# A change to a kernel

A Trainium2 kernel in raw Bass. Each change is traced through the code before it is run; then its result is given, and at the end why.

## The inputs

From the reference program:

~~~python
kernel_name = 'mk_gnn_preln_d1_gnn_r8_46fd88'
~~~

The reference program's inputs, by name, type and shape:

~~~text
x: float32 [12500, 160]
src: int32 [412500]
dst: int32 [412500]
edge_attr_10: float32 [412500, 10]
edge_attr_4: float32 [412500, 4]
node_vec1: float32 [12500, 1]
L0_gnn_W_si0: float32 [64, 64]
L0_gnn_W_si1: float32 [32, 32]
L0_gnn_W_l1_0: float32 [64, 64]
L0_gnn_W_l1_1: float32 [32, 32]
L0_gnn_W_l2_00: float32 [64, 64]
L0_gnn_W_l2_10: float32 [32, 64]
L0_gnn_W_l2_01: float32 [64, 32]
L0_gnn_W_l2_11: float32 [32, 32]
L0_gnn_W_fc1: float32 [10, 100]
L0_gnn_W_fc2: float32 [100, 192]
~~~

## The kernel

This version passes the check below. Parts that the changes do not touch are left out, as marked.

~~~python
import numpy as np
import concourse.bass as bass
from concourse import mybir
# ... lines 4 to 23 stand in the diff
    ALU = mybir.AluOpType
    ACT = mybir.ActivationFunctionType
# ... lines 26 to 45 stand in the diff
            return ctx.enter_context(nc.sbuf_tensor(name, shape, dt))
        def pb(name):
            return ctx.enter_context(nc.psum_tensor(name, [128, 512], f32))
        def sem(name):
            return ctx.enter_context(nc.semaphore(name))
# ... lines 51 to 62 stand in the diff
        w2 = sb("w2", [100, 192])
        pw = sb("pw", [128, 5, C])
        psc = sb("psc", [128, 5, C])
        st = sb("st", [128, NT, 6])
        mv = sb("mv", [128, NT, 2])
        nm = sb("nm", [128, NT])
        rs = sb("rs", [128, NT])
        nb = sb("nb", [128, NT])
        ar = sb("ar", [128, NT])
        tq = sb("tq", [128, 3, NT])
        hn = sb("hn", [128, 3, C])
        hp = sb("hp", [128, 2, C])
        hta = sb("hta", [128, 2, 256])
# ... lines 76 to 102 stand in the diff
        s_x = [sem(f"s_x{c}") for c in range(NLC)]
        s_w = sem("s_w")
        s_w1 = sem("s_w1")
        s_i = sem("s_i")
        s_b = sem("s_b")
# ... lines 108 to 113 stand in the diff
        s_ar = sem("s_ar")
        s_hn = sem("s_hn")
# ... lines 116 to 123 left out
        s_zero = sem("s_zero")
        s_pad = sem("s_pad")
        s_fl = sem("s_fl")
        s_ext = sem("s_ext")
        s_fs = sem("s_fs")
        chain = [0]
        def link(ins):
            chain[0] += 1
            ins.then_inc(s_dv, 1)
            V.wait_ge(s_dv, chain[0])
        xv = a["xp"].rearrange("(j p) c -> p j c", p=128)
# ... lines 135 to 149 stand in the diff
            AC.dma_start(t_, a[n_]).then_inc(s_w, 16)
# ... lines 151 to 157 stand in the diff
        V.memset(ones[:, :], 1.0).then_inc(s_one, 1)
        V.wait_ge(s_w, NW)
        V.tensor_scalar(bla[:, 0:64], bla[:, 0:64], 0.125, None, ALU.mult)
        V.tensor_scalar(bla[:, 64:128], bla[:, 64:128], C32, None, ALU.mult)
        V.tensor_scalar(blb[:, :], blb[:, :], C32, None, ALU.mult).then_inc(s_pw, 1)
        def stats(c):
# ... lines 164 to 166 left out
            link(m)
# ... lines 168 to 170 left out
            V.tensor_scalar(nm[:, c * LC:(c + 1) * LC], mv[:, c * LC:(c + 1) * LC, 0], -1.0, None,
                            ALU.mult).then_inc(s_nm, 1)
            if c % 2:
                k = slice((c // 2) * BC, (c // 2 + 1) * BC)
                V.tensor_scalar(tq[:, 0, k], mv[:, k, 1], EPS, None, ALU.add).then_inc(s_var, 1)
        def deviations(c):
# ... lines 177 to 184 left out
            V.tensor_tensor(ar[:, k], av[:, k], rs[:, k], ALU.mult).then_inc(s_ar, 1)
        def root(c):
            k = slice(c * BC, (c + 1) * BC)
            AC.wait_ge(s_var, c + 1)
            AC.activation(tq[:, 1, k], tq[:, 0, k], ACT.Sqrt).then_inc(s_sq, 1)
        third, others = [list(range(2, NT, 3)), [j for j in range(NT) if j % 3 != 2]]
        def centre(j):
            k = (j - 2) // 3 if j % 3 == 2 else others.index(j)
            if j % 3 == 2:
                PL.wait_ge(s_nm, j // LC + 1)
                if k >= 2:
                    PL.wait_ge(s_tp, third[k - 2] + 1)
                PL.tensor_scalar(hp[:, k % 2, :], x[:, j, :], mv[:, j, 0:1], 0.0, ALU.subtract,
                                 ALU.max).then_inc(s_hp, 1)
            else:
                AC.wait_ge(s_nm, j // LC + 1)
                if k >= 3:
                    AC.wait_ge(s_tp, others[k - 3] + 1)
                AC.activation(hn[:, k % 3, :], x[:, j, :], ACT.Relu, bias=nm[:, j:j + 1]).then_inc(s_hn, 1)
        def row_out(j):
            c, jj = divmod(j, LC)
            if j % BC == 0:
                AC.wait_ge(s_ar, j // BC + 1)
            AC.wait_ge(s_lp, j + 1)
            if jj == 0 and c >= 2:
                AC.wait_ge(s_T[c % 2], 16 * (c // 2))
            AC.activation(ls[:, c % 2, jj, :], bank[4 + j % 4][:, 0:C], ACT.Copy,
                          scale=ar[:, j:j + 1]).then_inc(s_lv, 1)
        def narrow(i):
            AC.wait_ge(s_tp, 2 * i + 2)
            if i >= 2:
                AC.wait_ge(s_lp, 2 * i - 2)
            AC.activation(htb[:, i % 2, :], bank[2 + i % 2][0:32, 0:256], ACT.Copy).then_inc(s_hb[i % 2], 1)
        def wide(i):
# ... lines 219 to 221 left out
            V.tensor_copy(hta[:, i % 2, :], bank[i % 2][:, 0:256]).then_inc(s_ha, 1)
        def turn(j):
# ... lines 224 to 234 left out
            PE.transpose(bank[2 + i % 2][0:32, o * 128:o * 128 + 128], h[:, 128:160],
                         ident[:, :]).then_inc(s_tp, 1)
        def lin(j):
# ... lines 238 to 243 left out
            PE.matmul(ov[:, 0:128], hta[:, i % 2, o * 128:o * 128 + 128], bla[:, :], start=True, stop=False,
                      skip_group_check=True)
            PE.matmul(ov[:, 128:160], htb[:, i % 2, o * 128:o * 128 + 128], blb[:, :], start=False, stop=True,
                      skip_group_check=True).then_inc(s_lp, 1)
# ... lines 248 to 250 left out
        for j in range(NT + 3):
# ... lines 252 to 255 left out
            if j == 2 * FP + 4:
                PE.wait_ge(s_fl, 1)
                PE.wait_ge(s_one, 1)
                PE.matmul(bank[2][32:33, 0:1], vio[:, 8:9], ones[:, :], start=True, stop=True,
                          skip_group_check=True).then_inc(s_fl, 1)
        LAG = 6
        AC.wait_ge(s_w, NW)
        root(0)
        for j in range(NT + LAG):
            if j < NT and j % BC == BC - 3 and j + 3 < NT:
                root(j // BC + 1)
            if j < NT:
                centre(j)
            if j >= 3 and j % 2 and (j - 3) // 2 < NT // 2:
                narrow((j - 3) // 2)
            if j >= LAG:
                row_out(j - LAG)
            if j == 2 * FP + 5:
# ... lines 274 to 325 stand in the diff
        nst, ndv = 2, 1
        pieces = test()
        for i in range(NT // 2):
# ... lines 329 to 339 left out
            if i == FP - 1:
                for _ in pieces:
                    pass
        tv = T.rearrange("(j p) c -> p j c", p=128)
        for c in range(NLC):
            SP.wait_ge(s_lv, (c + 1) * LC)
# ... lines 346 to 352 stand in the diff
        PE.wait_ge(s_lv, NT)
# ... lines 354 to 359 stand in the diff
        s_v5 = sem("s_v5")
# ... lines 361 to 387 stand in the diff
        def keep_four(j):
            AC.wait_ge(s_t4, j + 1)
            AC.activation(zt[:, 0:4, :], bank[7][:, :].rearrange("p (q n) -> p q n", q=4), ACT.Copy).then_inc(s_v4, 1)
        def turn_last(j):
            PE.wait_ge(s_v4, j + 1)
            PE.transpose(bank[7][0:96, 0:128], zz[:, j % 2, 512:ZW], ident[:, :]).then_inc(s_t5, 1)
        def keep_last(j):
            AC.wait_ge(s_t5, j + 1)
            AC.activation(zt[0:96, 4, :], bank[7][0:96, 0:128], ACT.Copy).then_inc(s_v5, 1)
        def second(j):
            PE.wait_ge(s_v5, j + 1)
            for q in range(5):
                n = 128 if q < 4 else 96
                m = PE.matmul(bank[7][:, 0:C], zt[0:n, q, :], pw[0:n, q, :], start=q == 0, stop=q == 4)
            m.then_inc(s_zo, 1)
        def residual(j):
            V.wait_ge(s_zo, j + 1)
            if j >= 2:
                V.wait_ge(s_st[j % 2], 16 * (j // 2))
            V.scalar_tensor_tensor(os[:, j % 2, :], bank[7][:, 0:C], av[:, j:j + 1], x[:, j, :], ALU.mult,
                                   ALU.add).then_inc(s_res, 1)
# ... lines 409 to 425 stand in the diff
        def table_there():
            PL.wait_ge(s_T[0], 16 * ((NLC + 1) // 2))
            PL.wait_ge(s_T[1], 16 * (NLC // 2))
# ... lines 429 to 435 stand in the diff
            s_wp = sem("s_wp")
            s_p = sem("s_p")
            s_oh = sem("s_oh")
# ... lines 439 to 466 stand in the diff
                if c >= 2:
                    SP.wait_ge(s_S, (c - 1) * EC)
# ... lines 469 to 481 stand in the diff
            if NEC > 1:
                load_e4(1)
            load_ea(3)
# ... lines 485 to 514 stand in the diff
                evac_sum(g)
                relu(g + 2)
# ... lines 517 to 524 stand in the diff
                if gg == 0:
# ... lines 526 to 545 stand in the diff
                    m = V.tensor_tensor(
                        p[:, :, s, 64:160].rearrange("p t (d c) -> p t d c", d=3),
                        w[:, :, 128 + 32 * s:160 + 32 * s].unsqueeze(2).to_broadcast([128, nt, 3, 32]),
                        y[:, :, 64:160].rearrange("p t (d c) -> p t d c", d=3), ALU.mult)
                m.then_inc(s_p, 1)
            V.wait_ge(s_lv, NT)
            V.tensor_copy(steps, iota[:, :]).then_inc(s_ip, 1)
# ... lines 553 to 632 stand in the diff
            f_ld = sem("f_ld")
            f_pe = sem("f_pe")
# ... lines 635 to 639 left out
            f_ix = sem("f_ix")
# ... lines 641 to 647 left out
            low = sb("low", [128, 128])
            one = sb("one", [128, 2], i32)
            ef = sb("ef", [128, 4])
            df = sb("df", [128, 3])
            ix = sb("ix", [128, 2, 4], i32)
# ... lines 653 to 656 left out
            SP.dma_start(A.rearrange("(p j) k c -> p j (k c)", p=128),
                         flat_zt[:, 0:4 * C].unsqueeze(1).to_broadcast([128, NT, 4 * C])).then_inc(f_0, 16)
            SP.dma_start(tri[:, :], a["tri"]).then_inc(f_0, 16)
# ... lines 660 to 662 left out
            with nc.Fori(0, NG * G) as i:
# ... lines 664 to 666 left out
                SP.dma_start(ea[0:10, 0, 0:128], a["ea_t"][:, bass.ds(e0, 128)]).then_inc(f_ld, 16)
                SP.dma_start(one[:, 0:1], a["src_f"][bass.ds(e0, 128), :]).then_inc(f_ld, 16)
                SP.dma_start(one[:, 1:2], a["dst_f"][bass.ds(e0, 128), :]).then_inc(f_ld, 16)
                SP.dma_start(row[:, :], a["dst_r"][:, bass.ds(e0, 128)].to_broadcast([128, 128])).then_inc(f_ld, 16)
                SP.dma_start(ef[:, :], a["e4_f"][bass.ds(e0, 128), :]).then_inc(f_ld, 16)
                for e in (PE, PL, V):
                    e.wait_ge(f_ld, 80)
                PL.indirect_dma_start(out=Y[:, 0, 0, :], out_offset=None, in_=T,
                                      in_offset=bass.IndirectOffsetOnAxis(ap=one[:, 0:1], axis=0)).then_inc(f_g, 16)
                PE.matmul(bank[0][0:100, 0:128], w1s[0:10, :], ea[0:10, 0, 0:128], start=True, stop=True).then_inc(f_pe, 1)
                AC.wait_ge(f_pe, 1)
                AC.activation(hs[:, 0, 0:128], bank[0][0:100, 0:128], ACT.Relu, scale=REL).then_inc(f_ac, 1)
                PE.wait_ge(f_ac, 1)
                PE.matmul(bank[2][:, 0:192], hs[:, 0, 0:128], w2[:, :], start=True, stop=True).then_inc(f_pe, 1)
# ... lines 681 to 685 left out
                flink(V.tensor_copy(df[:, 0:1], one[:, 1:2]))
                flink(V.tensor_scalar(sel[:, :], row[:, :], df[:, 0:1], None, ALU.is_equal))
                flink(V.tensor_tensor(low[:, :], sel[:, :], tri[:, :], ALU.mult))
                flink(V.tensor_reduce(df[:, 1:2], low[:, :], AX.X, ALU.max))
# ... lines 690 to 697 stand in the diff
                                          in_offset=bass.IndirectOffsetOnAxis(ap=ix[:, 0, k:k + 1], axis=0)
                                          ).then_inc(f_c, 16)
                V.wait_ge(f_g, once)
                V.wait_ge(f_pe, 2)
                for q in range(2):
                    V.tensor_tensor(P[:, 0, 0, q * C:q * C + 64], bank[2][:, 64 * q:64 * q + 64], Y[:, 0, 0, 0:64],
                                    ALU.mult)
                    m = V.tensor_tensor(
                        P[:, 0, 0, q * C + 64:(q + 1) * C].rearrange("p (d c) -> p d c", d=3),
# ... lines 707 to 709 left out
                for k in range(4):
                    q = min(k, 1)
                    V.tensor_scalar(M[:, k, :], P[:, 0, 0, q * C:(q + 1) * C], ef[:, k:k + 1], None,
                                    ALU.mult).then_inc(f_m, 1)
# ... lines 714 to 719 left out
                for q in range(2):
                    V.tensor_tensor(new[:, 2 * q:2 * q + 2, :], cur[:, 2 * q:2 * q + 2, :],
                                    bank[4 + q][:, 0:2 * C].rearrange("p (k c) -> p k c", k=2), ALU.add).then_inc(f_n, 1)
                PL.wait_ge(f_n, 2)
                for k in range(4):
                    PL.indirect_dma_start(out=A4, out_offset=bass.IndirectOffsetOnAxis(ap=ix[:, 1, k:k + 1], axis=0),
                                          in_=new[:, k, :], in_offset=None, bounds_check=NP * 4 - 1,
                                          oob_is_err=False).then_inc(f_s, 16)
                PL.wait_ge(f_s, four).then_inc(f_r, 1)
                nc.all_engine_barrier()
# ... lines 730 to 736 stand in the diff
    f = np.float32
    perm = np.concatenate([np.arange(64)] + [64 + np.arange(32) * 3 + d for d in range(3)])
    xp = np.zeros((NP, C), f)
    xp[:n_nodes] = v["x"][:, perm]
    avec = np.zeros((NP, 1), f)
    avec[:n_nodes] = v["node_vec1"]
    src = np.zeros(EP, np.int32)
    src[:n_edges] = v["src"]
    dst = np.full(EP, n_nodes - 1, np.int32)
    dst[:n_edges] = v["dst"]
    e4 = np.zeros((EP, 4), f)
    e4[:n_edges] = v["edge_attr_4"]
    ea = np.zeros((10, EP), f)
    ea[:, :n_edges] = v["edge_attr_10"].T
    w1s = np.zeros((48, 100), f)
# ... lines 752 to 763 stand in the diff
    bla[96:128, 96:128] = v["L0_gnn_W_l1_1"]
    pw = np.zeros((5 * 128, C), f)
    psc = np.zeros((5 * 128, C), f)
    k = 0.25 * 0.5 / np.sqrt(96.0)
    psc[160:] = k
    psc[0:64] = 1.0 / 8.0
    psc[64:160] = 1.0 / np.sqrt(32.0)
    pw[0:64, 0:64] = v["L0_gnn_W_si0"]
    pw[160:224, 0:64] = v["L0_gnn_W_l2_00"]
    for d in range(3):
# ... lines 774 to 801 stand in the diff
           for k, w in arrays.items()}
    aps["out"] = nc.dram_tensor("out", [plan(n_nodes, n_edges)[0] * 128, C], mybir.dt.float32,
                                kind="ExternalOutput").ap()
    build(nc, aps, n_nodes, n_edges)
def lay_back(out, n_nodes):
    back = np.concatenate([np.arange(64), (64 + np.arange(96).reshape(3, 32).T).reshape(-1)])
    return np.ascontiguousarray(out[:n_nodes][:, back])
# ... lines 809 to 817 left out
~~~

## The check

Each version is built for the chip and then run in the instruction-level simulator with its race detector on. The run must end, and the outputs must be finite and agree with the reference within bounds. A version can fail by a data race, a semaphore race, a deadlock, NaN or inf, wrong values, a read of memory that it has not written, or a refusal by the build. The simulator fills memory that was never written with NaN and refuses most reads of bytes that still belong to an earlier tile.

## Change 1, to the kernel above

~~~diff
--- before.py
+++ after.py
@@ -4,20 +4,22 @@
 from contextlib import ExitStack
 NODES, EDGES = 12500, 412500
 C = 160
-G = 6
-WIN = 32
+G = 4
+WIN = 8
 GE = G * 128
+SPAN = 80
 def plan(n_nodes, n_edges):
     nt = -(-n_nodes // 128)
     nt = -(-nt // 14) * 14
     ng = -(-n_edges // GE)
     return nt, ng
-def ready_from(n_nodes, n_edges):
+def reach(n_nodes, n_edges):
+    nt, ng = plan(n_nodes, n_edges)
     out = []
-    for j in range(plan(n_nodes, n_edges)[0]):
+    for j in range(nt):
         p = min(128 * (j + 1) / n_nodes, 1.0)
-        g = -(-n_edges * 128 * (j + 1) // (n_nodes * GE)) + 2 + int(np.ceil(16 * np.sqrt(p * (1 - p))))
-        out.append(max(g, out[-1] + 3) if out else g)
+        end = int(np.ceil(p * n_edges / 128 + 9 * np.sqrt(n_edges * p * (1 - p)) / 128)) + 2
+        out.append(max(min(end, G * ng), min(SPAN, G * ng)))
     return out
 def build(nc, a, n_nodes, n_edges):
     f32, i32, f32r = mybir.dt.float32, mybir.dt.int32, mybir.dt.float32r
@@ -26,20 +28,25 @@
     AX = mybir.AxisListType
     NT, NG = plan(n_nodes, n_edges)
     NP = NT * 128
-    NB = 4
+    NB = 6
     LC = 7
     NCUT = min(4, NG)
     BC = 14
-    EC = 8
+    EC = 12
     NEC = -(-NG // EC)
     REL = float(np.sqrt(2.0) / np.sqrt(10.0) / 10.0)
     C32 = float(1.0 / np.sqrt(32.0))
     EPS = 1e-5
     ZW = 608
     LAST = -(-n_edges // 128) - (NG - 1) * G
-    ready = ready_from(n_nodes, n_edges)
+    ends = reach(n_nodes, n_edges)
+    ready = [-(-e // G) for e in ends]
+    NCH = SPAN // 16
+    ROWS = max(NG * G, SPAN) * WIN
+    KB = -(-NG * G // 128)
     T = nc.dram_tensor("l_table", [NP, C], f32).ap()
     A = nc.dram_tensor("s_sums", [NP, 4, C], f32).ap()
+    B = nc.dram_tensor("s_tiles", [(ROWS + 1) * 8 * C], f32).ap()
     ctx = ExitStack()
     with ctx:
         def sb(name, shape, dt=f32):
@@ -51,12 +58,12 @@
         x = sb("x", [128, NT, C])
         src = sb("src", [128, NG * G], i32)
         rel = sb("rel", [128, NG, G])
-        bas = sb("bas", [128, 2, NG], i32)
-        dlt = sb("dlt", [128, NG])
+        pos = sb("pos", [128, NT, NCH])
+        bound = sb("bound", [128, 3, KB], i32)
         av = sb("av", [128, NT])
         ident = sb("ident", [128, 128])
-        dmat = sb("dmat", [128, 4])
-        iota = sb("iota", [128, WIN])
+        iota = sb("iota", [128, 128])
+        step8 = sb("step8", [128, 1])
         bla = sb("bla", [128, 128])
         blb = sb("blb", [32, 32])
         w1s = sb("w1s", [48, 100])
@@ -76,27 +83,29 @@
         htb = sb("htb", [32, 2, 256])
         ls = sb("ls", [128, 2, LC, C])
         vio = sb("vio", [128, 10])
-        ext = sb("ext", [128, 3, NCUT])
+        ext = sb("ext", [128, 2, NCUT])
+        gap = sb("gap", [128, 2, KB])
         ones = sb("ones", [128, 1])
         flag = sb("flag", [1, 1])
-        NY, NQ, NS = NB * G * C, 2 * G * 2 * C, 2 * G * 128
+        NY, NQ, NS = NB * G * C, 2 * G * 2 * C, 2 * G * 4 * WIN
         R = sb("R", [128, max(NY + NQ + NS, 2 * NG * G)])
         Y = R[:, 0:NY].rearrange("p (b t c) -> p b t c", b=NB, t=G)
         P = R[:, NY:NY + NQ].rearrange("p (b t c) -> p b t c", b=2, t=G)
         S = R[:, NY + NQ:NY + NQ + NS].rearrange("p (b t c) -> p b t c", b=2, t=G)
         dsti = R[:, 0:NG * G].bitcast(i32).rearrange("p (g t) -> p g t", t=G)
-        after = R[:, NG * G:2 * NG * G].rearrange("p (g t) -> p g t", t=G)
-        Cm = sb("Cm", [128, 2, 4])
+        bas = R[:, NG * G:2 * NG * G].bitcast(i32).rearrange("p (g t) -> p g t", t=G)
         ea = sb("ea", [48, 3, GE])
         e4 = sb("e4", [128, 2, EC, G, 4])
-        hs = sb("hs", [100, 2, GE])
-        E = sb("E", [128, 3, C])
+        hs = sb("hs", [100, 4, GE])
+        E = sb("E", [128, 3, 2 * C])
+        Z = sb("Z", [128, 2, NCH, 4 * 112])
+        D = sb("D", [128, 2, NCH, 128])
         zz = sb("zz", [128, 2, ZW])
         zt = sb("zt", [128, 5, 128])
         os = sb("os", [128, 2, C])
         bank = [pb(f"bank{i}") for i in range(8)]
-        steps = bank[4][:, 0:WIN]
-        oh = bank[4][:, WIN:WIN + 2 * G * WIN].rearrange("p (b t n) -> p b t n", b=2, t=G)
+        steps = bank[4][:, 0:128]
+        oh = bank[4][:, 128:128 + 2 * G * WIN].rearrange("p (b t n) -> p b t n", b=2, t=G)
         V, PE, AC, SP, PL = nc.vector, nc.tensor, nc.scalar, nc.sync, nc.gpsimd
         NLC = NT // LC
         NBC = NT // BC
@@ -108,6 +117,7 @@
         s_d = sem("s_d")
         s_dv = sem("s_dv")
         s_pw = sem("s_pw")
+        s_pos = sem("s_pos")
         s_nm = sem("s_nm")
         s_var = sem("s_var")
         s_sq = sem("s_sq")
@@ -135,15 +145,19 @@
         for c in range(NLC):
             SP.dma_start(x[:, c * LC:(c + 1) * LC, :], xv[:, c * LC:(c + 1) * LC, :]).then_inc(s_x[c], 16)
             if c == 1:
-                SP.dma_start(bas[:, :, :], a["bases"].unsqueeze(0).to_broadcast([128, 2, NG])).then_inc(s_b, 16)
+                SP.dma_start(bas[:, :, :], a["bases"].rearrange("o (g t) -> o g t", t=G).to_broadcast([128, NG, G])
+                             ).then_inc(s_b, 16)
+                SP.dma_start(bound[:, :, :], a["bound"]).then_inc(s_b, 16)
+                SP.dma_start(pos[:, :, :].bitcast(i32), a["pos"]).then_inc(s_b, 16)
                 SP.dma_start(dsti[:, :, :], a["dst_t"].rearrange("p (g t) -> p g t", t=G)).then_inc(s_d, 16)
         SP.dma_start(src[:, :], a["src_t"]).then_inc(s_i, 16)
-        SP.wait_ge(s_zero, 1)
         flat_zt = zt[:, :, :].rearrange("p q n -> p (q n)")
         NPAD = 0
-        for r in range(n_nodes, NP, 128):
-            n = min(128, NP - r)
-            SP.dma_start(A[r:r + n, :, :].rearrange("n k c -> n (k c)"), flat_zt[0:n, 0:4 * C]).then_inc(s_pad, 16)
+        for r in range(NG * G * WIN, ROWS, 128):
+            n = min(128, ROWS - r)
+            SP.wait_ge(s_zero, 1)
+            SP.dma_start(B[r * 8 * C:(r + n) * 8 * C].rearrange("(n q c) -> n q c", q=2, c=4 * C),
+                         flat_zt[0:n, 0:4 * C].unsqueeze(1).to_broadcast([n, 2, 4 * C])).then_inc(s_pad, 16)
             NPAD += 16
         NW = 0
         for t_, n_ in ((ident[:, :], "ident"), (bla[:, :], "bla"), (blb[:, :], "blb"), (av[:, :], "avec")):
@@ -151,7 +165,7 @@
             NW += 16
         NW1 = 0
         for t_, n_ in ((w1s[:, :], "w1s"), (w2[:, :], "w2"), (pw[:, :, :], "pw"), (psc[:, :, :], "psc"),
-                       (dmat[:, :], "dmat"), (iota[:, :], "iota")):
+                       (step8[:, :], "step8"), (iota[:, :], "iota")):
             PL.dma_start(t_, a[n_]).then_inc(s_w1, 16)
             NW1 += 16
         V.memset(zt[:, :, :], 0.0).then_inc(s_zero, 1)
@@ -274,52 +288,32 @@
                 AC.wait_ge(s_fl, 2)
                 AC.activation(flag[0:1, 0:1], bank[2][32:33, 0:1], ACT.Copy).then_inc(s_fs, 1)
         def test():
-            V.wait_ge(s_b, 16)
-            V.tensor_copy(dlt[:, 0:1], bas[:, 0, 0:1])
-            link(V.tensor_tensor(dlt[:, 1:NG], bas[:, 0, 1:NG], bas[:, 0, 0:NG - 1], ALU.subtract))
-            V.tensor_reduce(vio[:, 2:3], dlt[:, :], AX.X, ALU.max)
-            V.tensor_reduce(vio[:, 3:4], dlt[:, :], AX.X, ALU.min)
-            late = e4[:, :, :, :, :].rearrange("p b g t k -> p (b g t k)")
-            for q in range(0, NG, 2 * EC * G * 4):
-                n = min(2 * EC * G * 4, NG - q)
-                link(V.tensor_tensor(late[:, 0:n], bas[:, 0, q:q + n], bas[:, 1, q:q + n], ALU.subtract))
-                link(V.tensor_reduce(vio[:, 4:5], late[:, 0:n], AX.X, ALU.min))
-                link(V.tensor_tensor(vio[:, 3:4], vio[:, 3:4], vio[:, 4:5], ALU.min))
-                yield
+            V.wait_ge(s_b, 48)
+            V.tensor_tensor(gap[:, 0, :], bound[:, 0, :], bound[:, 1, :], ALU.subtract)
+            link(V.tensor_tensor(gap[:, 1, :], bound[:, 2, :], bound[:, 0, :], ALU.subtract))
+            V.tensor_reduce(vio[:, 2:3], gap[:, :, :], AX.XY, ALU.min).then_inc(s_ext, 1)
+            yield
             V.wait_ge(s_d, 16)
             for q in range(NCUT):
                 k = slice(q * NG // NCUT, (q + 1) * NG // NCUT)
-                n = k.stop - k.start
-                link(V.tensor_tensor(rel[:, k, :], dsti[:, k, :], bas[:, 0, k].unsqueeze(2).to_broadcast([128, n, G]),
-                                     ALU.subtract))
+                link(V.tensor_tensor(rel[:, k, :], dsti[:, k, :], bas[:, k, :], ALU.subtract))
                 yield
                 V.tensor_reduce(ext[:, 0, q:q + 1], rel[:, k, :], AX.XY, ALU.max)
                 yield
-                V.tensor_reduce(ext[:, 1, q:q + 1], rel[:, k, :], AX.XY, ALU.min)
+                V.tensor_reduce(ext[:, 1, q:q + 1], rel[:, k, :], AX.XY, ALU.min).then_inc(s_ext, 1)
                 yield
-                m = min(k.stop, NG - 1) - k.start
-                f = slice(k.start, k.start + max(m, 1))
-                nxt = slice(k.start + (m > 0), k.start + (m > 0) + max(m, 1))
-                link(V.tensor_tensor(after[:, f, :], dsti[:, f, :],
-                                     bas[:, 0, nxt].unsqueeze(2).to_broadcast([128, max(m, 1), G]), ALU.subtract))
-                yield
-                V.tensor_reduce(ext[:, 2, q:q + 1], after[:, f, :], AX.XY, ALU.max if m > 0 else ALU.min
-                                ).then_inc(s_ext, 1)
-                yield
-            V.wait_ge(s_ext, NCUT)
+            V.wait_ge(s_ext, NCUT + 1)
             V.tensor_reduce(vio[:, 0:1], ext[:, 0, :], AX.X, ALU.max)
-            V.tensor_reduce(vio[:, 9:10], ext[:, 2, :], AX.X, ALU.max)
             link(V.tensor_reduce(vio[:, 1:2], ext[:, 1, :], AX.X, ALU.min))
-            link(V.tensor_tensor(vio[:, 5:6], vio[:, 0:1], vio[:, 2:3], ALU.max))
-            link(V.tensor_tensor(vio[:, 6:7], vio[:, 1:2], vio[:, 3:4], ALU.min))
-            link(V.tensor_scalar(vio[:, 5:6], vio[:, 5:6], float(WIN - 1), None, ALU.is_gt))
-            link(V.scalar_tensor_tensor(vio[:, 6:7], vio[:, 6:7], 0.0, vio[:, 5:6], ALU.is_lt, ALU.add))
-            link(V.scalar_tensor_tensor(vio[:, 7:8], dlt[:, 0:1], 0.0, vio[:, 6:7], ALU.not_equal, ALU.add))
-            V.scalar_tensor_tensor(vio[:, 8:9], vio[:, 9:10], 0.0, vio[:, 7:8], ALU.is_gt, ALU.add).then_inc(s_fl, 1)
+            link(V.tensor_tensor(vio[:, 6:7], vio[:, 1:2], vio[:, 2:3], ALU.min))
+            link(V.tensor_scalar(vio[:, 5:6], vio[:, 0:1], float(WIN - 1), None, ALU.is_gt))
+            V.scalar_tensor_tensor(vio[:, 8:9], vio[:, 6:7], 0.0, vio[:, 5:6], ALU.is_lt, ALU.add).then_inc(s_fl, 1)
             yield
         def main_weights():
             V.wait_ge(s_w1, NW1)
             V.tensor_tensor(pw[:, :, :], pw[:, :, :], psc[:, :, :], ALU.mult).then_inc(s_pw, 1)
+            V.wait_ge(s_b, 48)
+            V.tensor_scalar(pos[:, :, :], pos[:, :, :].bitcast(i32), step8[:, 0:1], None, ALU.add).then_inc(s_pos, 1)
         stats(0)
         stats(1)
         deviations(0)
@@ -346,7 +340,9 @@
             SP.dma_start(tv[:, c * LC:(c + 1) * LC, :], ls[:, c % 2, :, :]).then_inc(s_T[c % 2], 16)
         for e in (SP, V, AC, PE, PL):
             e.wait_ge(s_fs, 1)
-            e.wait_ge(s_pad, NPAD)
+            if NPAD:
+                e.wait_ge(s_pad, NPAD)
+            e.wait_ge(s_pos, 1)
             e.wait_ge(s_pw, 2)
             e.wait_ge(s_w1, NW1)
         PL.wait_ge(s_i, 16)
@@ -354,6 +350,9 @@
         way = nc.values_load(flag[0:1, 0:1].bitcast(i32))
         s_z = [sem("s_z0"), sem("s_z1")]
         s_zn = sem("s_zn")
+        s_D = sem("s_D")
+        s_pl = sem("s_pl")
+        s_zv = sem("s_zv")
         s_t4 = sem("s_t4")
         s_v4 = sem("s_v4")
         s_t5 = sem("s_t5")
@@ -361,27 +360,61 @@
         s_zo = sem("s_zo")
         s_res = sem("s_res")
         s_st = [sem("s_st0"), sem("s_st1")]
-        def load_sums(j):
-            z, r = zz[:, j % 2, :], A[j * 128:(j + 1) * 128, :, :]
+        def load_tiles(j):
+            if j >= 2:
+                SP.wait_ge(s_pl, j - 1)
+            r0 = (ends[j] - SPAN if ends[j] > SPAN else 0) * WIN
+            for c in range(NCH):
+                o = (r0 + 128 * c) * 8 * C
+                r = B[o:o + 128 * 8 * C].rearrange("(p k c) -> p k c", k=4, c=2 * C)
+                d = B[o + 3 * C + 64:o + 3 * C + 64 + 128 * 8 * C].rearrange("(p x) -> p x", x=8 * C)[:, 0:3 * (2 * C + 32)]
+                z = Z[:, j % 2, c, :]
+                SP.dma_start(z[:, 0:C], r[:, 0, 0:C]).then_inc(s_z[j % 2], 16)
+                SP.dma_start(z[:, C:C + 192].rearrange("p (k c) -> p k c", k=3), r[:, 1:4, C:C + 64]
+                             ).then_inc(s_z[j % 2], 16)
+                SP.dma_start(z[:, C + 192:448].rearrange("p (k c) -> p k c", k=3),
+                             d.rearrange("p (k c) -> p k c", k=3)[:, :, 0:32]).then_inc(s_z[j % 2], 16)
+        def load_nodes(j):
+            z = zz[:, j % 2, :]
+            r = A[j * 128:(j + 1) * 128, :, :]
             if j >= 2:
                 SP.wait_ge(s_t5, j - 1)
             SP.dma_start(z[:, 160:320], r[:, 0, :]).then_inc(s_z[j % 2], 16)
-            SP.dma_start(z[:, 320:416], r[:, 1, 0:96]).then_inc(s_z[j % 2], 16)
-            for k in (2, 3):
-                o = 416 + 96 * (k - 2)
-                SP.dma_start(z[:, o:o + 64], r[:, k, 0:64]).then_inc(s_z[j % 2], 16)
-                SP.dma_start(z[:, o + 64:o + 96], r[:, k, 32 + 32 * k:64 + 32 * k]).then_inc(s_z[j % 2], 16)
+            SP.dma_start(z[:, 320:512].rearrange("p (k c) -> p k c", k=3), r[:, 1:4, 0:64]).then_inc(s_z[j % 2], 16)
+            for k in range(3):
+                SP.dma_start(z[:, 512 + 32 * k:544 + 32 * k], r[:, 1 + k, 64 + 32 * k:96 + 32 * k]
+                             ).then_inc(s_z[j % 2], 16)
+        def places(j):
+            if j >= 2:
+                V.wait_ge(s_pl, j - 1)
+            V.scalar_tensor_tensor(D[:, j % 2, :, :], pos[:, j, :].unsqueeze(2).to_broadcast([128, NCH, 128]),
+                                   float(-128 * j), steps.unsqueeze(1).to_broadcast([128, NCH, 128]), ALU.add,
+                                   ALU.is_equal).then_inc(s_D, 1)
+        def place(j):
+            PE.wait_ge(s_z[j % 2], 48 * NCH * (j // 2 + 1))
+            PE.wait_ge(s_D, j + 1)
+            if j:
+                PE.wait_ge(s_res, j)
+            for c in range(NCH):
+                m = PE.matmul(bank[7][:, 0:448], D[:, j % 2, c, :], Z[:, j % 2, c, :], start=c == 0, stop=c == NCH - 1)
+            m.then_inc(s_pl, 1)
+        def keep_sums(j):
+            AC.wait_ge(s_pl, j + 1)
+            AC.activation(zz[:, j % 2, 160:ZW], bank[7][:, 0:448], ACT.Copy).then_inc(s_zv, 1)
         def norm(j):
             if j >= 2:
                 AC.wait_ge(s_t5, j - 1)
             AC.wait_ge(s_ar, NBC)
             AC.activation(zz[:, j % 2, 0:C], x[:, j, :], ACT.Relu, bias=nb[:, j:j + 1],
                           scale=rs[:, j:j + 1]).then_inc(s_zn, 1)
-        def turn_four(j):
-            PE.wait_ge(s_z[j % 2], 96 * (j // 2 + 1))
+        def turn_four(j, placed):
+            if placed:
+                PE.wait_ge(s_zv, j + 1)
+            else:
+                PE.wait_ge(s_z[j % 2], 80 * (j // 2 + 1))
+                if j:
+                    PE.wait_ge(s_res, j)
             PE.wait_ge(s_zn, j + 1)
-            if j:
-                PE.wait_ge(s_res, j)
             for q in range(4):
                 m = PE.transpose(bank[7][:, q * 128:(q + 1) * 128], zz[:, j % 2, q * 128:(q + 1) * 128], ident[:, :])
             m.then_inc(s_t4, 1)
@@ -409,17 +442,33 @@
         def store_rows(j):
             SP.wait_ge(s_res, j + 1)
             SP.dma_start(a["out"][j * 128:(j + 1) * 128, :], os[:, j % 2, :]).then_inc(s_st[j % 2], 16)
-        def finish(left):
+        def after(left, placed):
             for j in range(NT):
                 if left(j, 0):
-                    load_sums(j)
-                if j and left(j - 1, 5):
+                    if placed:
+                        load_tiles(j)
+                    else:
+                        load_nodes(j)
+                if j and left(j - 1, 6):
                     store_rows(j - 1)
-                for d, step in ((0, norm), (2, turn_four), (2, keep_four), (3, turn_last), (3, keep_last), (4, second),
-                                (5, residual)):
-                    if left(j, d):
-                        step(j)
-            if left(NT - 1, 5):
+                if left(j, 0):
+                    norm(j)
+                if placed and left(j, 1):
+                    places(j)
+                if placed and left(j, 2):
+                    place(j)
+                    keep_sums(j)
+                if left(j, 3):
+                    turn_four(j, placed)
+                    keep_four(j)
+                if left(j, 4):
+                    turn_last(j)
+                    keep_last(j)
+                if left(j, 5):
+                    second(j)
+                if left(j, 6):
+                    residual(j)
+            if left(NT - 1, 6):
                 store_rows(NT - 1)
             for b in range(2):
                 SP.wait_ge(s_st[b], 16 * ((NT - b + 1) // 2))
@@ -429,7 +478,7 @@
         with nc.If(way == 0):
             s_ea = [sem(f"s_ea{b}") for b in range(3)]
             s_e4 = [sem(f"s_e4{b}") for b in range(2)]
-            s_y = [[sem(f"s_y{b}_{u}") for u in range(3)] for b in range(NB)]
+            s_y = [[sem(f"s_y{b}_{u}") for u in range(2)] for b in range(NB)]
             s_ip = sem("s_ip")
             s_h = sem("s_h")
             s_hs = sem("s_hs")
@@ -439,28 +488,29 @@
             s_S = sem("s_S")
             s_o = sem("s_o")
             s_e = sem("s_e")
-            s_out = sem("s_out")
+            s_out = [sem("s_out0"), sem("s_out1")]
             def at(g, d):
                 return [j for j in range(NT) if ready[j] + d == g]
-            def tiles(g):
-                return G if g < NG - 1 else LAST
-            def units(g):
-                return range(-(-tiles(g) // 2))
+            def tiles(g, u):
+                return range(2 * u, min(2 * u + 2, G if g < NG - 1 else LAST))
+            def pairs(g):
+                return [u for u in range(2) if tiles(g, u)]
             table_there()
             for g in range(NG):
-                for t in range(tiles(g)):
-                    if g >= NB and t % 2 == 0:
-                        PL.wait_ge(s_p, 3 * (g - NB) + t // 2 + 1)
-                    k = g * G + t
-                    PL.indirect_dma_start(
-                        out=Y[:, g % NB, t, :], out_offset=None, in_=T,
-                        in_offset=bass.IndirectOffsetOnAxis(ap=src[:, k:k + 1], axis=0),
-                    ).then_inc(s_y[g % NB][t // 2], 16)
+                for u in pairs(g):
+                    if g >= NB:
+                        PL.wait_ge(s_p, 2 * (g - NB) + u + 1)
+                    for t in tiles(g, u):
+                        k = g * G + t
+                        PL.indirect_dma_start(
+                            out=Y[:, g % NB, t, :], out_offset=None, in_=T,
+                            in_offset=bass.IndirectOffsetOnAxis(ap=src[:, k:k + 1], axis=0),
+                        ).then_inc(s_y[g % NB][u], 16)
             def load_ea(p):
                 if 2 * p >= NG:
                     return
                 if p >= 3:
-                    SP.wait_ge(s_h, 4 * (p - 2))
+                    SP.wait_ge(s_h, 2 * (p - 2))
                 SP.dma_start(ea[:, p % 3, :], a["ea_p"][p, :, :]).then_inc(s_ea[p % 3], 16)
             def load_e4(c):
                 n = min(EC, NG - c * EC)
@@ -469,13 +519,16 @@
                 SP.dma_start(e4[:, c % 2, 0:n, :, :],
                              a["e4_t"][:, c * EC * G:(c * EC + n) * G, :].rearrange("p (g t) k -> p g t k", t=G)
                              ).then_inc(s_e4[c % 2], 16)
+            def stored(n):
+                for b in range(2):
+                    if n > b:
+                        SP.wait_ge(s_out[b], 16 * ((n - b + 1) // 2))
             def store(g):
-                b = SP.value_load(bas[0:1, 0, g:g + 1])
-                b = SP.snap(b, min_val=0, max_val=NP - WIN)
                 SP.wait_ge(s_e, g + 1)
-                if g:
-                    SP.wait_ge(s_out, 16 * g)
-                SP.dma_start(A[bass.ds(b, WIN), :, :].rearrange("n k c -> k n c"), E[:, g % 3, :]).then_inc(s_out, 16)
+                if g >= 2:
+                    SP.wait_ge(s_out[g % 2], 16 * (g // 2))
+                SP.dma_start(B[g * 128 * 2 * C:(g + 1) * 128 * 2 * C].rearrange("(p c) -> p c", c=2 * C), E[:, g % 3, :]
+                             ).then_inc(s_out[g % 2], 16)
             load_e4(0)
             for p in range(3):
                 load_ea(p)
@@ -485,30 +538,27 @@
             for g in range(NG):
                 if g % EC == EC // 2 and 1 <= g // EC and g // EC + 1 < NEC:
                     load_e4(g // EC + 1)
+                for j in at(g, 0):
+                    stored(g)
+                    load_tiles(j)
                 store(g)
                 if g % 2:
                     load_ea(g // 2 + 4)
-                for j in at(g, 0):
-                    load_sums(j)
-                for j in at(g, 5):
+                for j in at(g, 6):
                     store_rows(j)
-            SP.wait_ge(s_out, 16 * NG)
+            stored(NG)
             def relu(g):
                 if g >= NG:
                     return
-                if g >= 2:
-                    AC.wait_ge(s_wp, wunits(g - 1))
-                for i in range(2):
-                    AC.wait_ge(s_h, 2 * g + i + 1)
-                    AC.activation(hs[:, g % 2, i * 384:(i + 1) * 384], bank[i][0:100, 0:384], ACT.Relu,
-                                  scale=REL).then_inc(s_hs, 1)
+                if g >= 4:
+                    AC.wait_ge(s_wp, 2 * g - 6)
+                AC.wait_ge(s_h, g + 1)
+                AC.activation(hs[:, g % 4, :], bank[g % 2][0:100, 0:GE], ACT.Relu, scale=REL).then_inc(s_hs, 1)
             def evac_sum(g):
                 AC.wait_ge(s_o, g + 1)
                 if g >= 3:
-                    AC.wait_ge(s_out, 16 * (g - 2))
-                AC.activation(E[:, g % 3, :], bank[5 + g % 2][:, 0:C], ACT.Copy).then_inc(s_e, 1)
-            def wunits(g):
-                return 3 * g
+                    AC.wait_ge(s_out[(g - 3) % 2], 16 * ((g - 3) // 2 + 1))
+                AC.activation(E[:, g % 3, :], bank[5 + g % 2][:, 0:2 * C], ACT.Copy).then_inc(s_e, 1)
             relu(0)
             relu(1)
             for g in range(NG):
@@ -517,8 +567,10 @@
                 for j in at(g, 0):
                     norm(j)
                 for j in at(g, 2):
+                    keep_sums(j)
+                for j in at(g, 3):
                     keep_four(j)
-                for j in at(g, 3):
+                for j in at(g, 4):
                     keep_last(j)
             def windows(g):
                 c, gg = divmod(g, EC)
@@ -526,20 +578,19 @@
                     V.wait_ge(s_e4[c % 2], 16 * (c // 2 + 1))
                 if g >= 2:
                     V.wait_ge(s_o, g - 1)
-                V.tensor_tensor(oh[:, g % 2, :, :], steps.unsqueeze(1).to_broadcast([128, G, WIN]),
+                V.tensor_tensor(oh[:, g % 2, :, :], steps[:, 0:WIN].unsqueeze(1).to_broadcast([128, G, WIN]),
                                 rel[:, g, :].unsqueeze(2).to_broadcast([128, G, WIN]), ALU.is_equal).then_inc(s_oh, 1)
-                V.tensor_scalar(Cm[:, g % 2, :], dmat[:, :], dlt[:, g:g + 1], None, ALU.is_equal)
                 V.wait_ge(s_oh, g + 1)
-                V.tensor_tensor(S[:, g % 2, :, :].rearrange("p t (k n) -> p t k n", k=4),
-                                oh[:, g % 2, :, :].unsqueeze(2).to_broadcast([128, G, 4, WIN]),
-                                e4[:, c % 2, gg, :, :].unsqueeze(3).to_broadcast([128, G, 4, WIN]),
+                V.tensor_tensor(S[:, g % 2, :, :].rearrange("p t (n k) -> p t n k", k=4),
+                                oh[:, g % 2, :, :].unsqueeze(3).to_broadcast([128, G, WIN, 4]),
+                                e4[:, c % 2, gg, :, :].unsqueeze(2).to_broadcast([128, G, WIN, 4]),
                                 ALU.mult).then_inc(s_S, 1)
             def weigh(g, u):
-                nt = min(2, tiles(g) - 2 * u)
-                w = bank[2 + (3 * g + u) % 2][:, 0:192 * nt].rearrange("p (t c) -> p t c", t=nt)
+                nt = len(tiles(g, u))
+                w = bank[2 + u][:, 0:192 * nt].rearrange("p (t c) -> p t c", t=nt)
                 y = Y[:, g % NB, 2 * u:2 * u + nt, :]
                 p = P[:, g % 2, 2 * u:2 * u + nt, :].rearrange("p t (s c) -> p t s c", s=2)
-                V.wait_ge(s_wp, 3 * g + u + 1)
+                V.wait_ge(s_wp, 2 * g + u + 1)
                 V.tensor_tensor(p[:, :, :, 0:64], w[:, :, 0:128].rearrange("p t (s c) -> p t s c", s=2),
                                 y[:, :, 0:64].unsqueeze(2).to_broadcast([128, nt, 2, 64]), ALU.mult)
                 for s in range(2):
@@ -553,80 +604,70 @@
             V.wait_ge(s_ip, 1)
             for g in range(NG):
                 windows(g)
-                for u in units(g):
-                    V.wait_ge(s_y[g % NB][u], 32 * (g // NB) + 16 * min(2, tiles(g) - 2 * u))
+                for u in pairs(g):
+                    V.wait_ge(s_y[g % NB][u], 32 * (g // NB) + 16 * len(tiles(g, u)))
                     weigh(g, u)
-                for j in at(g, 5):
+                for j in at(g, 1):
+                    places(j)
+                for j in at(g, 6):
                     residual(j)
             dense = ident[:, :].bitcast(mybir.dt.bfloat16)
             def stir(b):
                 PE.matmul(b[:, 0:512], dense[:, 0:128], dense.unsqueeze(1).to_broadcast([128, 2, 256]), start=True,
                           stop=True, skip_group_check=True)
-            def radial(g):
-                if g % 2 == 0:
-                    PE.wait_ge(s_ea[g // 2 % 3], 16 * (g // 6 + 1))
+            def radial(p):
+                PE.wait_ge(s_ea[p % 3], 16 * (p // 3 + 1))
                 for i in range(2):
-                    if g >= 1:
-                        PE.wait_ge(s_hs, 2 * (g - 1) + i + 1)
-                    stir(bank[i])
+                    if 2 * p + i >= NG:
+                        return
+                    if p:
+                        PE.wait_ge(s_hs, 2 * p + i - 1)
                     r = slice(32 * i, 32 * i + 10)
-                    o = g % 2 * 384
-                    PE.matmul(bank[i][0:100, 0:384], w1s[r, :], ea[r, g // 2 % 3, o:o + 384], start=True,
-                              stop=True).then_inc(s_h, 1)
+                    PE.matmul(bank[i][0:100, 0:GE], w1s[r, :], ea[r, p % 3, :], start=True, stop=True).then_inc(s_h, 1)
             def weights(g, u):
-                n = 3 * g + u
-                PE.wait_ge(s_hs, 2 * g + (1 if u == 0 else 2))
-                if n >= 2:
-                    PE.wait_ge(s_p, n - 1)
-                stir(bank[2 + n % 2])
-                for t in range(2 * u, min(2 * u + 2, tiles(g))):
+                PE.wait_ge(s_hs, g + 1)
+                if g:
+                    PE.wait_ge(s_p, 2 * (g - 1) + u + 1)
+                b = bank[2 + u]
+                stir(b)
+                stir(b)
+                for t in tiles(g, u):
                     o = t - 2 * u
-                    m = PE.matmul(bank[2 + n % 2][:, o * 192:(o + 1) * 192], hs[:, g % 2, t * 128:(t + 1) * 128],
-                                  w2[:, :], start=True, stop=True, skip_group_check=True)
+                    m = PE.matmul(b[:, o * 192:(o + 1) * 192], hs[:, g % 4, t * 128:(t + 1) * 128], w2[:, :], start=True,
+                                  stop=True, skip_group_check=True)
                 m.then_inc(s_wp, 1)
-            def sums(g, u):
+            def sums(g):
                 b = bank[5 + g % 2]
-                last = u == units(g)[-1]
-                if u == 0:
-                    PE.wait_ge(s_S, g + 1)
-                    if g >= 2:
-                        PE.wait_ge(s_e, g - 1)
-                PE.wait_ge(s_p, 3 * g + u + 1)
-                for t in range(2 * u, min(2 * u + 2, tiles(g))):
-                    for k in range(4):
-                        q = slice(32 * k, 32 * k + 32)
-                        o = 0 if k == 0 else C
-                        m = PE.matmul(b[q, 0:C], S[:, g % 2, t, q], P[:, g % 2, t, o:o + C], start=t == 0,
-                                      stop=t == tiles(g) - 1)
-                if last:
-                    if g:
-                        PE.wait_ge(s_e, g)
-                        for k in range(4):
-                            m = PE.matmul(b[32 * k:32 * k + 1, 0:C], Cm[:, g % 2, k:k + 1], E[:, (g - 1) % 3, :],
-                                          start=False, stop=True, skip_group_check=True)
-                    m.then_inc(s_o, 1)
+                PE.wait_ge(s_S, g + 1)
+                if g >= 2:
+                    PE.wait_ge(s_e, g - 1)
+                PE.wait_ge(s_p, 2 * g + len(pairs(g)))
+                for t in range(G):
+                    q = slice(32 * t, 32 * t + 32)
+                    m = PE.matmul(b[q, 0:2 * C], S[:, g % 2, t, :], P[:, g % 2, t, :], start=True, stop=True)
+                m.then_inc(s_o, 1)
             for i in range(6):
                 PE.matmul(bank[5][:, 0:512], ident[:, :], x[:, 0:4, 0:128], start=True, stop=True)
             radial(0)
-            if NG > 1:
-                radial(1)
-            for u in units(0):
+            for u in pairs(0):
                 weights(0, u)
             for g in range(NG):
-                for u in range(3):
-                    if u in units(g):
-                        sums(g, u)
-                    if g + 1 < NG and u in units(g + 1):
-                        weights(g + 1, u)
-                if g + 2 < NG:
-                    radial(g + 2)
+                if g + 1 < NG:
+                    weights(g + 1, 0)
+                sums(g)
+                if g + 1 < NG and 1 in pairs(g + 1):
+                    weights(g + 1, 1)
+                if g % 2 == 0 and g + 2 < NG:
+                    radial(g // 2 + 1)
                 for j in at(g, 2):
-                    turn_four(j)
+                    place(j)
                 for j in at(g, 3):
+                    turn_four(j, True)
+                for j in at(g, 4):
                     turn_last(j)
-                for j in at(g, 4):
+                for j in at(g, 5):
                     second(j)
-            finish(lambda j, d: ready[j] + d >= NG)
+            after(lambda j, d: ready[j] + d >= NG, True)
         with nc.Else():
             table_there()
             f_0 = sem("f_0")
@@ -690,8 +731,9 @@
                 flink(V.tensor_scalar(df[:, 2:3], df[:, 1:2], BIG, None, ALU.mult))
                 flink(V.scalar_tensor_tensor(df[:, 1:2], df[:, 0:1], 4.0, df[:, 2:3], ALU.mult, ALU.add))
                 for k in range(4):
-                    V.tensor_scalar(ix[:, 0, k:k + 1], df[:, 0:1], 4.0, float(k), ALU.mult, ALU.add)
-                    V.tensor_scalar(ix[:, 1, k:k + 1], df[:, 1:2], float(k), None, ALU.add).then_inc(f_ix, 1)
+                    q = float(k)
+                    V.tensor_scalar(ix[:, 0, k:k + 1], df[:, 0:1], 4.0, q, ALU.mult, ALU.add)
+                    V.tensor_scalar(ix[:, 1, k:k + 1], df[:, 1:2], q, None, ALU.add).then_inc(f_ix, 1)
                 PL.wait_ge(f_ix, 4)
                 for k in range(4):
                     PL.indirect_dma_start(out=cur[:, k, :], out_offset=None, in_=A4,
@@ -730,7 +772,7 @@
                 for q in (f_ld, f_pe, f_ac, f_v, f_ix, f_m, f_n):
                     PL.sem_clear(q)
                 nc.all_engine_barrier()
-            finish(lambda j, d: True)
+            after(lambda j, d: True, False)
 def lay_out(v, n_nodes, n_edges):
     NT, NG = plan(n_nodes, n_edges)
     NP, EP = NT * 128, NG * GE
@@ -752,12 +794,12 @@
     for r in (0, 32):
         w1s[r:r + 10] = v["L0_gnn_W_fc1"]
     NR = -(-NG // 2)
-    pairs = np.zeros((10, NR * 4 * 384), f)
-    pairs[:, :n_edges] = v["edge_attr_10"].T
-    pairs = pairs.reshape(10, NR, 2, 2, 384).transpose(1, 3, 0, 2, 4).reshape(NR, 2, 10, 768)
-    ea_p = np.zeros((NR, 48, 768), f)
-    ea_p[:, 0:10] = pairs[:, 0]
-    ea_p[:, 32:42] = pairs[:, 1]
+    both = np.zeros((10, NR * 2 * GE), f)
+    both[:, :n_edges] = v["edge_attr_10"].T
+    both = both.reshape(10, NR, 2, GE).transpose(1, 2, 0, 3)
+    ea_p = np.zeros((NR, 48, GE), f)
+    ea_p[:, 0:10] = both[:, 0]
+    ea_p[:, 32:42] = both[:, 1]
     bla = np.zeros((128, 128), f)
     bla[0:64, 0:64] = v["L0_gnn_W_l1_0"]
     bla[64:96, 64:96] = v["L0_gnn_W_l1_1"]
@@ -774,28 +816,35 @@
         q = slice(64 + 32 * d, 96 + 32 * d)
         pw[64 + 32 * d:96 + 32 * d, q] = v["L0_gnn_W_si1"]
         pw[224 + 32 * d:256 + 32 * d, q] = v["L0_gnn_W_l2_11"]
-        r = 320 + 96 * d
+        r, t = 320 + 64 * d, 512 + 32 * d
         pw[r:r + 64, q] = v["L0_gnn_W_l2_01"]
-        pw[r + 64:r + 96, 0:64] = v["L0_gnn_W_l2_10"]
-        psc[r + 64:r + 96] = k / np.sqrt(3.0)
+        pw[t:t + 32, 0:64] = v["L0_gnn_W_l2_10"]
+        psc[t:t + 32] = k / np.sqrt(3.0)
     fold = lambda m: np.ascontiguousarray(m.reshape(5, 128, C).transpose(1, 0, 2))
-    bases = np.zeros((2, NG), np.int32)
-    bases[0] = dst[::GE]
-    ready = ready_from(n_nodes, n_edges)
-    for j in range(NT):
-        if ready[j] < NG:
-            bases[1, ready[j]] = 128 * (j + 1)
-    col = np.arange(128)
-    dmat = np.where(col[:, None] // WIN == np.arange(4)[None, :], col[:, None] % WIN, -999).astype(f)
+    bases = dst[::128].astype(np.int32)
+    ends = np.array(reach(n_nodes, n_edges))
+    first = np.maximum(ends - SPAN, 0)
+    tile = np.arange(NG * G)
+    seen = (tile >= first[:, None]) & (tile < ends[:, None])
+    low = 128 * np.argmax(seen, axis=0)
+    top = NT - 1 - np.argmax(seen[::-1], axis=0)
+    high = np.where(top == NT - 1, 1 << 20, 128 * (top + 1)) - WIN
+    KB = -(-NG * G // 128)
+    bound = np.zeros((3, KB * 128), np.int32)
+    bound[:, :NG * G] = bases, low, high
+    far = np.full(len(tile) + SPAN, -(1 << 20), np.int32)
+    far[:len(tile)] = bases
+    pos = far[first[None, :, None] + 16 * np.arange(SPAN // 16) + np.arange(128)[:, None, None] // WIN]
     return {
         "xp": xp, "avec": np.ascontiguousarray(avec.reshape(NT, 128).T), "src_t": np.ascontiguousarray(src.reshape(-1, 128).T),
-        "dst_t": np.ascontiguousarray(dst.reshape(-1, 128).T), "bases": bases,
+        "dst_t": np.ascontiguousarray(dst.reshape(-1, 128).T), "bases": bases.reshape(1, -1), "pos": pos.astype(np.int32),
+        "bound": np.ascontiguousarray(bound.reshape(3, KB, 128).transpose(2, 0, 1)),
         "src_f": src.reshape(-1, 1), "dst_f": dst.reshape(-1, 1), "dst_r": dst.reshape(1, -1), "e4_f": e4,
         "tri": np.tril(np.ones((128, 128), f), -1),
         "e4_t": np.ascontiguousarray(e4.reshape(-1, 128, 4).transpose(1, 0, 2)), "ea_t": ea, "ea_p": ea_p,
         "bla": bla, "blb": v["L0_gnn_W_l1_1"], "w1s": w1s, "w2": v["L0_gnn_W_fc2"], "pw": fold(pw), "psc": fold(psc),
-        "ident": np.eye(128, dtype=f), "dmat": dmat,
-        "iota": np.ascontiguousarray(np.broadcast_to(np.arange(WIN, dtype=f), (128, WIN))),
+        "ident": np.eye(128, dtype=f), "step8": (np.arange(128) % WIN).astype(f).reshape(-1, 1),
+        "iota": np.ascontiguousarray(np.broadcast_to(np.arange(128, dtype=f), (128, 128))),
     }
 def program(nc, arrays, n_nodes, n_edges):
     aps = {k: nc.dram_tensor("in_" + k, list(w.shape), mybir.dt.from_np(w.dtype), kind="ExternalInput").ap()
~~~

### Trace

1. Hunks in order.
 - Constants: G 6→4, WIN 32→8, GE 512, SPAN 80. `ready_from` becomes `reach`, with `ends` and `ready`. NB 6, EC 12, NCH 5, and a DRAM scratch B.
 - SBUF: `bas` moves into R. New are pos, bound, step8, gap, Z, D. E doubles, hs gets 4 slots, and iota is 128 wide. Bank 4 holds `steps` (128 columns) and `oh`.
 - Loads: bas, bound and pos add 48 to s_b. Padding goes to B.
 - `test()` is rewritten. `main_weights` adds step8 into pos and raises s_pos.
 - Tail stages: `load_tiles`, `load_nodes`, `places`, `place`, `keep_sums`, with s_D, s_pl, s_zv. Bank 7 serves place, turn_four, turn_last and second.
 - Main path: gathers by pairs, two s_out semaphores, `stored`, `store` into B, relu per group, `sums` on bank 5/6, and the new stage offsets 0 to 6.
 - Host: bases per tile, bound, pos, and the new row order of pw/psc.

2. Sizes at 12500 nodes and 412500 edges. NT = 98. NG = ceil(412500/512) = 806, so there are 3224 tiles. LAST = 3223 - 3220 = 3. ROWS = 25792, so `range(NG*G*WIN, ROWS, 128)` is empty, NPAD = 0, and `if NPAD` skips that wait. No unwritten B row remains, since stores for g = 0..805 cover 806·32 = 25792 rows.

3. Is B's layout read as written? S is `p t (n k)`, so the sum for tile t, node n, coefficient k lands on partition 32t+4n+k with 320 columns. `store` writes 128·320 = 40960 elements, which is 32 rows of 1280. `load_tiles` reads `(p k c)` with c = 320, matching this. For the diagonal part, k=1 starts at 2C+C+64 = 3C+64, and each next k adds 2C+32 = 352. The last piece ends at 544+704+32 = 1280, inside the row, and the extra row in B covers the slice bound. The column count is 160+192+96 = 448, equal to `z[:, 160:ZW]`. The host places rows at 320+64d and 512+32d, so the layouts agree.

4. Are `sums` legal for the last group? All four t run with `start=True`, each in its own 32-partition quadrant, 320 fp32 wide, under the 512-column bank limit the Trainium skill gives in its PSUM page. For g = 805, t = 3 reads P slot 1, last written by group 803. Its e4 is zero, so S is zero and the product is a finite zero. The wait `2*g + len(pairs(g))` = 1612 equals 806·2, so it is met.

5. Does `stored(g)` order the scratch reads? With stores alternating between s_out[0] and s_out[1], n = 20 waits for 160 on each, meaning all of groups 0..19. A tile with ready = 20 reads only tiles below 80. Each later store on one parity first waits for the previous one, so the counts cannot mix. That ordering holds.

6. Count of s_z: three DMAs per c, five c, 16 each = 240 = `48 * NCH`. Reuse of Z waits on `s_pl` ≥ j-1, which place(j-2) raises. This closes.

7. Now the schedule. Old `ready_from` ended with `max(g, out[-1] + 3)`, which kept node blocks apart. `reach` has only `max(min(end, G * ng), min(SPAN, G * ng))`. By hand:
 - j=0: p = 0.01024, mean 33 tiles, 9·64.7/128 = 4.55, ceil 38, +2 = 40, raised to 80.
 - j=1: p = 0.02048, mean 66, 9·91/128 = 6.40, ceil 73, +2 = 75, raised to 80.
 - j=2: mean 99, 9·110.8/128 = 7.8, ceil 107, +2 = 109.

 So `ends` begins 80, 80, 109 and `ready` begins 20, 20, 28. Blocks 0 and 1 share a group.

8. Does one group with two blocks work on PE? At g = 22, `for j in at(g, 2): place(j)` emits place(0), then place(1). For j = 1, `if j: PE.wait_ge(s_res, j)` waits for s_res ≥ 1, before bank 7 is overwritten.
 s_res is raised only by residual. residual(0) begins with `V.wait_ge(s_zo, 1)`. s_zo is raised by second(0), which PE emits at `at(g, 5)`, group 25, after turn_four(0) at 23 and turn_last(0) at 24. All of these stand behind place(1) on the same PE stream. A semaphore wait stops that stream, so second(0) is never reached, s_zo stays 0, residual(0) never runs, and s_res stays 0.

9. Could another line release it? `after` calls residual only after the main loop, and V itself would still wait on s_zo. No other printed increment of s_res exists. AC runs keep_sums(0) in group 22, then blocks in keep_sums(1) on s_pl ≥ 2. V soon blocks on s_p/s_wp order because PE issues no more weights. The cycle is place(1) → residual(0) → second(0) → place(1).

10. Is the branch with this loop taken? `way == 0` needs rel in 0..7 and nonnegative gaps. At 33 edges per node, 128 sorted edges span about five nodes, and leaving eight would need seven nodes summing below 127 against a mean of 231. Bounds use nine deviations. So with evenly drawn destinations the fast branch runs. Only the Else branch (`after(..., False)`, one block after another) or a very small NG would avoid the cycle.

11. Other blocks: the mean spacing is 33 tiles, about 8 groups, above the four groups between place and residual. The end gives ready 794, 802, 806, the last handled in `after`, in j order. Only the pair 0, 1 collides.

12. Remaining operands: `places` reads one PSUM input (`steps`) and pos from SBUF, which is within the one-PSUM-input rule. pos is written by the DMA, then converted under s_b ≥ 48. hs with four slots waits `2*g - 6`, which is all weights through group g-4. SBUF grows by roughly 10 KB, chiefly Z. Several allocations are left out, so the total cannot be formed.

13. Weighing: layout, counts and ordering hold, but the removed spacing of `ready` puts blocks 0 and 1 in one group, and PE then waits in place(1) for work queued behind it. This is certain on every schedule once the fast branch is taken, and comes before any output is finished. The forecast is a deadlock.

Verdict before the run: it deadlocks (chance of passing: 4 in 100).

### Result

The version deadlocked.

~~~text
DeadlockException: Deadlock detected!
simulate(): machine quiescent with 29 timeline(s) still parked — deadlock:
  Core 0: DVE waits for PE, PE waits for DVE.
  The program has branches, so an instruction said to be still to come may never run.
  Core 0: DVE is stuck at I-24825 (TensorTensor, kernel.py:594): s_wp (Sem176) is 48 and must be >= 49. PE I-36842 (Matmult, kernel.py:636) would add 1, but comes 9 instructions after I-3
~~~

## Trying a fix

Steps 7 and 8 found it. `s_wp` at 48 covers groups 0 to 23; 49 is `weights(24, 0)`, queued on PE behind the parked `place(1)`. The message is cut afterwards. Neighbouring `ready` values need four groups between them; `ends` can stay, so the host layout holds.

~~~diff
--- before.py
+++ after.py
@@ -41,5 +41,7 @@
     LAST = -(-n_edges // 128) - (NG - 1) * G
     ends = reach(n_nodes, n_edges)
-    ready = [-(-e // G) for e in ends]
+    ready = []
+    for e in ends:
+        ready.append(max(-(-e // G), ready[-1] + 4) if ready else -(-e // G))
     NCH = SPAN // 16
     ROWS = max(NG * G, SPAN) * WIN
~~~

At the sizes of step 2, `ready` begins 20, 24, 28, 36. `second(0)` is issued in group 25 and `place(1)` in group 26, whose weights PE issued in group 25, so `residual(0)` can run. Delay only enlarges what `stored` covers; values beyond NG fall to `after` in order. No space or count changes. The risk is a hidden fault in the tail stages, which had not finished a block before; passing is likely. Chance of passing: 85 in 100.

The patched version passed the check.

The passing run confirms that four groups between neighbouring `ready` values remove the block without hiding a second fault under this check; no chip ran the patched version. It cures the fault. At the trace's sizes only block 1's start moves, from group 20 to 24, which gives up its overlap with block 0's first stages. `reach`, `ends` and the rest of the change stay; no hunk was tested alone.

## Why change 1 failed

The deciding rule comes from the code: a wait must not precede, on its own queue, work that its increment depends on. Before the change, `max(g, out[-1] + 3)` in `ready_from` kept neighbouring blocks apart under the older stage offsets. The Trainium skill's PSUM page has matmuls start and complete in program order, so a chip would hang too (not run).

The trace in hindsight. Steps 7 and 8 decided it, and both hold. Step 2's remark that no unwritten B row remains is false: B's extra last row is never written, though no load reads it, so the outcome does not turn on it. The result settles step 10, which assumed evenly drawn destinations: `weigh` stands only under `way == 0`, so the fast branch ran. Step 12 left the space total open because allocations are left out; the run started, so the build found room. The layout, padding and scratch ordering of steps 2 to 6 are supported by the patched version, which passed with those lines unchanged.

To carry over. When a change rewrites the schedule of pipelined stages on in-order engines, recompute the start groups of all neighbouring blocks, clamped starts included, and check that each wait still stands, on its own queue, behind the work that its increment depends on. Here `place` has offset 2 and `second` offset 5, and within a group PE is given `place` first, so the gap must exceed three groups.
